# A change to a kernel

A Trainium2 kernel in raw Bass. Each change is traced through the code before it is run; then its result is given, and at the end why.

## The inputs

From the reference program:

~~~python
kernel_name = 'mk_adaln_d2_jaxref_r8_ba14d4'
~~~

The reference program's inputs, by name, type and shape:

~~~text
L0_attn_x: float32 [32, 256, 128]
L0_attn_Wq: float32 [128, 128]
L0_attn_Wk: float32 [128, 128]
L0_attn_Wv: float32 [128, 128]
L0_attn_Wo: float32 [128, 128]
L0_attn_ln_g: float32 [128]
L0_attn_ln_b: float32 [128]
L0_attn_head_scales: float32 [8]
L0_attn_head_dirs: float32 [8, 3]
L0_ffn_gate_w: bfloat16 [32, 128]
L0_ffn_bias: float32 [32]
L0_ffn_W1: bfloat16 [32, 128, 64]
L0_ffn_W3: bfloat16 [32, 128, 64]
L0_ffn_W2: bfloat16 [32, 64, 128]
L0_ffn_sw1: bfloat16 [64, 128]
L0_ffn_sw3: bfloat16 [64, 128]
L0_ffn_sw2: bfloat16 [128, 64]
L0_c: float32 [32, 128]
L0_wmod: float32 [128, 768]
L1_attn_Wk: float32 [128, 128]
L1_attn_bk: float32 [128]
L1_attn_Wq: float32 [128, 128]
L1_attn_bq: float32 [128]
L1_attn_Wv: float32 [128, 128]
L1_attn_bv: float32 [128]
L1_attn_Wbeta: float32 [16, 128]
L1_attn_bbeta: float32 [16]
L1_attn_conv_k: float32 [128, 4]
L1_attn_conv_q: float32 [128, 4]
L1_attn_conv_v: float32 [128, 4]
L1_attn_rms_w: float32 [8]
L1_attn_Wout: float32 [128, 128]
L1_attn_bout: float32 [128]
L1_ffn_norm_scale: float32 [128]
L1_ffn_w_router: float32 [8, 128]
L1_ffn_w_up: float32 [8, 704, 128]
L1_ffn_w_down: float32 [8, 128, 352]
L1_c: float32 [32, 128]
L1_wmod: float32 [128, 768]
~~~

## The kernel

This version passes the check below. Parts that the changes do not touch are left out, as marked.

~~~python
from contextlib import ExitStack
import numpy as np
import concourse.bass as bass
from concourse import mybir
F32 = mybir.dt.float32
BF16 = mybir.dt.bfloat16
U32 = mybir.dt.uint32
ALU = mybir.AluOpType
ACT = mybir.ActivationFunctionType
AX = mybir.AxisListType
B, T, D = 32, 256, 128
N = B * T
LN_EPS = 1e-5
RMS_EPS = 1e-6
CH = 512
NCH = N // CH
BPC = CH // T
H0, DH0 = 8, 16
GROUPS, PER = 2, 4
SLOT = 32
KB = T // SLOT
NEG = -1e30
SCALE0 = 1.0 / DH0 ** 0.5
GEO_D = 3
E0, I0, K0, CAP = 32, 64, 4, 2 * 512 * 4 // 32
H1, DH1, CONV = 16, 8, 4
# ... lines 27 to 33 stand in the diff
    f = {}
    f["ident"] = np.eye(128)
    f["center"] = np.eye(128) - 1.0 / 128
    f["mean"] = np.full((128, 128), 1.0 / 128)
    half = DH0 // 2
    inv = (1.0 / np.float32(10000.0) ** (np.arange(0, DH0, 2, dtype=np.float32) / np.float32(DH0))).astype(np.float32)
    freqs = np.outer(np.arange(T, dtype=np.float32), inv).astype(np.float32).astype(np.float64)
    cos, sin = np.zeros((128, T)), np.zeros((128, T))
    for i in range(128):
        cos[i] = np.cos(freqs[:, i % half])
        sin[i] = np.sin(freqs[:, i % half]) * (-1 if i % DH0 < half else 1)
    f["rope"] = np.concatenate([cos, sin], axis=1)
# ... lines 46 to 60 left out
    for half in range(2):
        f[f"head_sum{half}"] = (h[:, None] == (m % H1)[None, :]) & (m // H1 == half)[None, :]
# ... lines 63 to 70 left out
    f["iota"] = np.broadcast_to(np.arange(TILES1, dtype=np.float64), (128, TILES1))
# ... lines 72 to 75 left out
    f["choice_row"] = 128.0 * (tile + choice * (N // 128) + 1.0).reshape(1, -1) + p[:, None]
    f = {k: np.ascontiguousarray(v, dtype=np.float32) for k, v in f.items()}
    b = {}
    b["spread_bf"] = (p % (2 * SLOT) < SLOT)[:, None] & (slot[:, None] == slot[None, :])
    late = slot[:, None] < np.arange(2 * SLOT)[None, :]
    own, none = np.where(late, NEG, 0.0), np.zeros((128, SLOT))
    b["mask_pair"] = np.concatenate([own, none, own[:, 0:SLOT]], axis=1)
    b["mask_turned"] = np.tile(np.where(slot[:, None] > np.arange(SLOT)[None, :], NEG, 0.0), (1, 2))
    b = {k: np.ascontiguousarray(v, dtype=np.float32) for k, v in b.items()}
# ... lines 85 to 96 left out
class Scope(ExitStack):
# ... lines 98 to 101 left out
    def sb(self, name, shape, dt=F32):
        return self.enter_context(self.nc.sbuf_tensor(f"{self.name}_{name}", shape, dt))
    def ps(self, name, shape=(128, 512), dt=F32):
        return self.enter_context(self.nc.psum_tensor(f"{self.name}_{name}", list(shape), dt))
    def sems(self, names, tag=""):
        made = {n: self.nc.alloc_semaphore(f"{self.name}_{n}{tag}") for n in names.split()}
        self.taken += made.values()
        return Named(made)
# ... lines 110 to 113 left out
    def block(self, drain=True):
        while Scope.retired:
            self.nc.clear_and_free_semaphores(Scope.retired.pop())
        return self.enter_context(self.nc.Block(no_gpsimd_drain=not drain))
# ... lines 118 to 122 left out
def refine_roots(nc, dve, y, t, v, made, at):
    if at:
        dve.wait_ge(made, at)
    nc.vector.scalar_tensor_tensor(t, y, Rstd.CUBE, y, ALU.mult, ALU.mult).then_inc(made, 1)
    dve.wait_ge(made, at + 1)
    nc.vector.tensor_tensor(t, t, v, ALU.mult).then_inc(made, 1)
    dve.wait_ge(made, at + 2)
    nc.vector.scalar_tensor_tensor(t, t, -1.25 / Rstd.CUBE, t, ALU.add, ALU.mult).then_inc(made, 1)
    dve.wait_ge(made, at + 3)
    nc.vector.scalar_tensor_tensor(y, t, 1.875, y, ALU.add, ALU.mult).then_inc(made, 1)
    dve.wait_ge(made, at + 4)
    nc.vector.scalar_tensor_tensor(t, y, -0.5, y, ALU.mult, ALU.mult).then_inc(made, 1)
    dve.wait_ge(made, at + 5)
    nc.vector.tensor_tensor(t, t, v, ALU.mult).then_inc(made, 1)
    dve.wait_ge(made, at + 6)
    nc.vector.scalar_tensor_tensor(y, t, 1.5, y, ALU.add, ALU.mult).then_inc(made, 1)
# ... lines 139 to 142 left out
def load_phase(nc, dram, g):
# ... lines 144 to 146 left out
    with Scope(nc, "load") as s:
        rows = s.sb("rows", [128, 4, PAR, TILES, D])
# ... lines 149 to 169 left out
        c = s.sems("ln_in stats moments v guess newton shift c_in wmod0_in wmod1_in tables_in tables_bf_in silu_done"
                   " mod_done mod_read abs_done sign_done sign_scaled mod_ready")
        k = [s.sems("rows_in0 rows_in1 rows_in2 rows_in3 unit by_channel modulated by_token unit2 by_channel2 xn x_turned passed", par) for par in range(PAR)]
        block = s.block()
        x_rows = dram["x"].rearrange("b t c -> (b t) c")
        cols = lambda i, par: bass.ds(i * (PAR * CH) + par * CH, CH)
        both = range(PAR)
# ... lines 177 to 258 left out
        def _(act):
            def modulate(i):
                for par in both:
# ... lines 262 to 265 left out
                    for j in range(BPC):
                        b = batch(i, par, j)
                        last = nc.scalar.activation(h[:, i % 3, par, j * T:(j + 1) * T], channel[par][:, j * T:(j + 1) * T],
                                                    ACT.Identity, scale=g.mod[:, 0, 1, bass.ds(b, 1)],
# ... lines 270 to 300 left out
        def _(dve):
# ... lines 302 to 346 left out
            def modulation(layer):
# ... lines 348 to 350 left out
                for part in range(2):
                    nc.vector.tensor_scalar(g.mod[:, layer, 3 * part + 1, :], g.mod[:, layer, 3 * part + 1, :],
                                            1.0, None, ALU.add)
                    gate = g.mod[:, layer, 3 * part + 2, :]
# ... lines 355 to 402 left out
WIDE = tuple(T - SLOT * n for n in range(KB))
# ... lines 404 to 407 left out
PAIRS, HALF = PER // 2, 2 * SLOT
PAIR_OFF = [SLOT * (2 * (n // 2) * (n // 2 + 1) + n % 2 * (2 * (n // 2) + 2)) for n in range(KB + 1)]
def attention_phase(nc, dram, g):
    with Scope(nc, "attn") as s:
# ... lines 412 to 430 left out
        turned = s.sb("turned", [128, GROUPS, KB * T])
# ... lines 432 to 440 left out
        k = s.sems("w_in cleared signed ones share_ready qk_made v_made rows_made crossed sines straight qk_ready q_diag v_turned"
# ... lines 442 to 444 left out
        by_unit = [s.sems("made max_read exped", n) for n in range(NU + 1)]
# ... lines 446 to 449 left out
        both = range(GROUPS)
# ... lines 451 to 466 left out
        def _(pe):
# ... lines 468 to 487 left out
            def scores(b, par, u):
# ... lines 489 to 493 left out
                for n, c, size in odd:
                    for gr, side, rows, out in quarters:
                        two = S[out, gr, c - size:c + size].rearrange("p (n j) -> p n j", n=2)
                        nc.tensor.matmul(two[:, :, size - 2 * SLOT:size], g.t("spread_bf")[rows, out],
                                         g.t("mask_pair")[rows, :].rearrange("p (n j) -> p n j", n=2),
                                         start=n == odd[0][0], stop=False, skip_group_check=True,
                                         tile_position=(HALF * gr, HALF * side))
                for n, c, size in UNITS[u]:
                    for gr, side, rows, out in quarters:
                        seen = SLOT * (n + 1) if n in TRIMMED else size
                        last = nc.tensor.matmul(S[out, gr, c:c + seen], q_diag[rows, par, n, of_side[side]], kk[rows, par, 0:seen],
                                                start=False, stop=n == UNITS[u][-1][0], skip_group_check=True,
                                                tile_position=(HALF * gr, HALF * side))
                last.then_inc(by_unit[u].made, 1)
            def geo(b, par, u, parts):
# ... lines 509 to 514 left out
                for group in (starts[0:2], starts[2:]):
                    apart = group[1] - group[0] if len(group) == 2 else SLOT
                    for gr, side, rows, out in quarters:
                        if group:
                            own = S[out, gr, group[0]:group[0] + len(group) * apart].rearrange("p (n j) -> p n j", n=len(group))
                            nc.tensor.matmul(own[:, :, 0:SLOT], g.t("spread_bf")[rows, out],
                                             g.t("mask_turned")[rows, 0:len(group) * SLOT].rearrange("p (n j) -> p n j", j=SLOT),
                                             start=u != C and group[0] == starts[0], stop=False, skip_group_check=True,
                                             tile_position=(HALF * gr, HALF * side))
# ... lines 524 to 528 left out
                last.then_inc(by_unit[u].made, 1)
# ... lines 530 to 581 left out
        def _(act):
            act.wait_ge(k.cleared, 3)
            def geo_exps(b, u, parts):
                S = buffer(b, u)
                act.wait_ge(by_unit[u].made, b + 1)
# ... lines 587 to 605 left out
            def gate(b):
# ... lines 607 to 627 left out
        def _(dve):
# ... lines 629 to 638 left out
            def front_moving(b, par):
# ... lines 640 to 644 left out
                if b > 1:
                    dve.wait_ge(by_unit[B_].made, b - 1)
                nc.vector.scalar_tensor_tensor(query_rows[:, par, :], q_rows_ps[:, 0:T], g.t("row_cap")[:, 0:1], run_max[:, :],
                                               ALU.min, ALU.mult).then_inc(k.moving, 1)
            def read_max(b, u):
                S = buffer(b, u)
                dve.wait_ge(by_unit[C if u == 2 else u].made, b + 1)
# ... lines 652 to 720 left out
        def _(pool):
# ... lines 722 to 741 left out
            def rotate(b, par):
# ... lines 743 to 747 left out
                if b > 1:
                    pool.wait_ge(k.rows_made, b - 1)
                    pool.wait_ge(k.q_diag, b - 1)
                    for u in (1, 2):
                        pool.wait_ge(by_unit[u].made, b - 1)
# ... lines 753 to 758 left out
            def spread_queries(b, par):
                pool.wait_ge(k.qk_ready, b + 1)
                if b > 1:
                    for u in (1, 2):
                        pool.wait_ge(by_unit[u].made, b - 1)
# ... lines 764 to 769 left out
            def spread_keys(b, par):
                pool.wait_ge(k.keys_copied, b + 1)
                if b > 1:
                    pool.wait_ge(by_unit[B_].made, b - 1)
# ... lines 774 to 808 left out
TILES = CH // 128
ROW = D + E0
def route_phase(nc, dram, g):
# ... lines 812 to 817 left out
    with Scope(nc, "route") as s:
# ... lines 819 to 822 left out
        before = s.sb("before", [128, 128], BF16)
# ... lines 824 to 833 left out
        rows = s.sb("rows", [128, 2, SIDE, ROW])
# ... lines 835 to 857 left out
        c = s.sems("w_in experts_in zeroed consts cleared zero_out centered squared var var_turned v guess newton inv unit modulated"
                   " logits turned score rows_read route mask placed counted owned slot spread off by_slot slots_added"
                   " slots_done held tail by_slot_rest")
        rows_out = [s.sems("rows_out", n).rows_out for n in range(2)]
# ... lines 862 to 868 left out
        half = lambda par: slice(par * CH, (par + 1) * CH)
# ... lines 870 to 892 left out
        def _(pe):
# ... lines 894 to 906 left out
            def score_and_turn(i):
# ... lines 908 to 914 left out
                last.then_inc(c.turned, 1)
# ... lines 916 to 962 left out
        def _(act):
# ... lines 964 to 980 left out
            def copy_rows(i):
                act.wait_ge(c.turned, i + 1)
                if i > 1:
                    act.wait_ge(rows_out[i % 2], 16 * (i // 2))
                nc.scalar.activation(rows[:, i % 2, :, 0:D], var[:, :].rearrange("p (j c) -> p j c", c=D), ACT.Copy).then_inc(c.rows_read, 1)
# ... lines 986 to 1030 left out
        def _(dve):
# ... lines 1032 to 1035 left out
            nc.vector.tensor_copy(before[:, :], g.t("before")).then_inc(c.consts, 1)
# ... lines 1037 to 1126 left out
            nc.vector.tensor_scalar(free[:, :], held[:, 0, :], -1.0, 1.0, ALU.mult, ALU.add).then_inc(c.tail, 1)
            nc.vector.scalar_tensor_tensor(held[:, 1, :], held[:, 2, :], 128.0, held[:, 1, :], ALU.mult, ALU.add)\
                .then_inc(c.tail, 1)
            dve.wait_ge(c.tail, 2)
            nc.vector.scalar_tensor_tensor(held[:, 1, :], free[:, :], g.t("past"), held[:, 1, :], ALU.mult, ALU.add)\
                .then_inc(c.tail, 1)
            dve.wait_ge(c.tail, 3)
            nc.vector.tensor_copy(g.slot_token[:, :], held[:, 1, :])
def experts_phase(nc, dram, g):
    LAST = E0 // PAR - 1
    AHEAD = 8
    with Scope(nc, "exp") as s:
# ... lines 1139 to 1142 left out
        rows = s.sb("rows", [128, E0 * ROW])
        y = s.sb("y", [128, E0 * D])
        xgT = s.sb("xgT", [128, PAR, 128])
        gate = s.sb("gate", [I0, PAR, 128])
        hid = s.sb("hid", [I0, PAR, 128])
        gate_s = s.sb("gate_s", [I0, CH])
        hid_s = s.sb("hid_s", [I0, CH])
        turned = s.ps("turned")
        up = [s.ps(f"up{n}") for n in range(2)]
        down = [s.ps(f"down{n}") for n in range(2)]
        gate_ps, val_ps, shared = s.ps("gate_ps"), s.ps("val_ps"), s.ps("shared")
        c = s.sems("sw_ready w13 w2 turned x_copied up gate hid down y up_s gate_s hid_s shared x_done added0 added1")
        gathered = [s.sems("gathered", n).gathered for n in range(LAST + 1)]
# ... lines 1156 to 1177 left out
        def _(pe):
            def turn(i):
                pe.wait_ge(gathered[i], 16 * PAR)
                pe.wait_ge(c.x_copied, i)
# ... lines 1182 to 1184 left out
                last.then_inc(c.turned, 1)
            def make_up(i):
                pe.wait_ge(c.x_copied, i + 1)
                if i > 1:
                    pe.wait_ge(c.hid, i - 1)
# ... lines 1190 to 1194 left out
                last.then_inc(c.up, 1)
            def make_down(i):
                pe.wait_ge(c.hid, i + 1)
# ... lines 1198 to 1202 left out
                last.then_inc(c.down, 1)
            def shared_up(i):
                pe.wait_ge(c.hid_s, i)
                nc.tensor.matmul(gate_ps[0:I0, :], sw[:, 0, :], g.xnT[:, chunk(i)], start=True, stop=True)
                nc.tensor.matmul(val_ps[0:I0, :], sw[:, 1, :], g.xnT[:, chunk(i)], start=True, stop=True).then_inc(c.up_s, 1)
# ... lines 1208 to 1227 left out
        def _(act):
            def copy_x(i):
                act.wait_ge(c.turned, i + 1)
                act.wait_ge(c.up, i)
                nc.scalar.activation(xgT[:, :, :].rearrange("p n t -> p (n t)"), turned[:, 0:PAR * 128], ACT.Copy).then_inc(c.x_copied, 1)
            def silu(i):
                act.wait_ge(c.up, i + 1)
                act.wait_ge(c.hid, i)
                nc.scalar.activation(gate[:, :, :].rearrange("p n t -> p (n t)"), up[i % 2][0:I0, 0:PAR * 128], ACT.Silu)\
                    .then_inc(c.gate, 1)
            def shared_silu(i):
                act.wait_ge(c.up_s, i + 1)
                act.wait_ge(c.hid_s, i)
                nc.scalar.activation(gate_s[:, :], gate_ps[0:I0, :], ACT.Silu).then_inc(c.gate_s, 1)
            nc.scalar.activation(sw2[:, :], g.sw2_bf[:, :], ACT.Copy).then_inc(c.sw_ready, 1)
            nc.scalar.activation(w2[:, :, :], g.w2_bf[:, :, :], ACT.Copy).then_inc(c.w2, 1)
# ... lines 1244 to 1251 left out
        def _(dve):
            nc.vector.tensor_copy(sw[:, :, :], g.sw_bf[:, :, :]).then_inc(c.sw_ready, 1)
            nc.vector.tensor_copy(w13[:, :, :], g.w13_bf[:, :, :]).then_inc(c.w13, 1)
            def hidden(i):
                dve.wait_ge(c.gate, i + 1)
                dve.wait_ge(c.down, i)
                nc.vector.tensor_tensor(hid[:, :, :].rearrange("p n t -> p (n t)"), gate[:, :, :].rearrange("p n t -> p (n t)"),
                                        up[i % 2][0:I0, PAR * 128:2 * PAR * 128], ALU.mult).then_inc(c.hid, 1)
            def output(i):
                dve.wait_ge(c.down, i + 1)
# ... lines 1262 to 1265 left out
            def shared_hidden(i):
                dve.wait_ge(c.gate_s, i + 1)
                dve.wait_ge(c.shared, i)
                nc.vector.tensor_tensor(hid_s[:, :], gate_s[:, :], val_ps[0:I0, :], ALU.mult).then_inc(c.hid_s, 1)
# ... lines 1270 to 1287 left out
GT = 8
def project_phase(nc, dram, g):
# ... lines 1290 to 1294 left out
    with Scope(nc, "proj") as s:
# ... lines 1296 to 1319 left out
        made = [s.ps(f"made{n}") for n in range(4)]
        sums = s.ps("sums", (128, 512))
        wide = s.ps("wide")
        c = s.sems("w_in wide zeroed picks stats moments norm_v own guess newton shift length inv_made scale_made"
                   " tap_sum v_ready")
        k = [s.sems("rows_even rows_odd summed turned x_added x_even x_odd by_token unit by_channel modulated made0 made1 made2 made3"
# ... lines 1326 to 1330 left out
        both = range(PAR)
# ... lines 1332 to 1376 left out
        def _(pe):
            def turn(i):
                for par in both:
# ... lines 1380 to 1384 left out
                    last.then_inc(k[par].turned, 1)
# ... lines 1386 to 1398 left out
            def make_k(i):
                for par in both:
# ... lines 1401 to 1403 left out
                    nc.tensor.matmul(made[par][:, :], w[:, 0, :], moving(i, par), start=True, stop=True).then_inc(k[par].made0, 1)
# ... lines 1405 to 1435 left out
            def widen(i, n):
# ... lines 1437 to 1445 left out
                for half in halves:
                    for par in both:
                        last = nc.tensor.matmul(widened(n, par)[:, half * T:(half + 1) * T], pick[group(n, par), half, :],
                                                inv[group(n, par), :], start=True, stop=True,
                                                tile_position=(group(n, par).start, 0))
# ... lines 1451 to 1556 left out
        def _(dve):
# ... lines 1558 to 1575 left out
            def add_experts(i):
                for par in both:
                    dve.wait_ge(k[par].turned, i + 1)
# ... lines 1579 to 1666 left out
        def _(pool):
# ... lines 1668 to 1705 left out
            def step(i):
                if i == -2:
                    sum_rows(0)
                    weights()
                    for half in halves:
                        nc.gpsimd.tensor_scalar(pick[:, half, :].rearrange("p (h d) -> p h d", d=DH1),
                                                g.t("by_head")[:, :, None].to_broadcast([128, HEADS, DH1]),
                                                g.t("of_half")[:, half:half + 1], None, ALU.mult).then_inc(c.picks, 1)
# ... lines 1714 to 1724 left out
def delta_phase(nc, dram, g):
    COLS = B * DH1
    HALF = B // 2
    PAIRS = T // 2
    BODY = 2 * GT
    BODIES = T // BODY
    QUAD = 4
# ... lines 1732 to 1737 left out
    with Scope(nc, "delta") as s:
# ... lines 1739 to 1750 left out
        k = s.sems("zeroed product overlap cut less pairs_ready b_in v_rows v_in k_rows q_rows scaled A m3 m3_last out_made evac")
        by_half = [s.sems("m1 u m2 W", h) for h in range(2)]
# ... lines 1753 to 1775 left out
        def late(i, n):
            return not isinstance(i, int) or n > 0
        @block.tensor
        def _(pe):
# ... lines 1780 to 1796 left out
            def outputs(quad, parity):
# ... lines 1798 to 1801 left out
                for half in range(2):
                    for j in range(4):
                        last = nc.tensor.matmul(out_ps[parity][SLOT * j:SLOT * j + SLOT, 0:QUAD * B], g.t(f"head_sum{half}"),
                                                m3[:, parity, :, 4 * half + j, :], start=half == 0, stop=half == 1,
                                                tile_position=(0, SLOT * j))
# ... lines 1807 to 1826 left out
        def _(act):
            def rates(i, group):
# ... lines 1829 to 1831 left out
                first = BODY * i + GT * group
                nc.scalar.activation(b_ps[group % 2][:, 0:GT * B].rearrange("p (t b) -> p t b", b=B),
                                     by_token(g.bT, first, GT), ACT.Copy).then_inc(k.b_in, 1)
            def rows_of_values(group):
                if group > 1:
                    act.wait_ge(k.v_in, group - 1)
                nc.scalar.activation(v_rows[:, group % 2], by_token(g.vT, GT * group, GT), ACT.Copy).then_inc(k.v_rows, 1)
            def rows_of_keys(group):
# ... lines 1840 to 1842 left out
                nc.scalar.activation(k_rows[:, group % 2], by_token(g.kT, GT * group, GT), ACT.Copy).then_inc(k.k_rows, 1)
            def rows_of_queries(group):
# ... lines 1845 to 1847 left out
                nc.scalar.activation(q_rows[:, group % 2], by_token(g.qT, GT * group, GT), ACT.Copy).then_inc(k.q_rows, 1)
# ... lines 1849 to 1858 left out
            def scale(step):
# ... lines 1860 to 1862 left out
                nc.scalar.activation(sW[:, step % RING, :], W[:, step % RING].rearrange("p d b -> p (d b)"), ACT.Copy,
                                     scale=g.t("step")[:, bass.ds(step, 1)]).then_inc(k.scaled, 1)
# ... lines 1865 to 1985 left out
        def _(pool):
# ... lines 1987 to 1993 left out
            def body(i):
                for t in range(BODY):
# ... lines 1996 to 2004 left out
                    if t % QUAD == QUAD - 1:
# ... lines 2006 to 2011 left out
                        first = t // QUAD % 2 * QUAD
# ... lines 2013 to 2016 left out
def mix_phase(nc, dram, g):
# ... lines 2018 to 2028 left out
    with Scope(nc, "mix") as s:
# ... lines 2030 to 2045 left out
        rows = s.sb("rows", [128, 2, PAR, TILES, K1, ROW1])
# ... lines 2047 to 2058 left out
        before = s.sb("before", [128, 128], BF16)
# ... lines 2060 to 2064 left out
        first = s.sb("first", [128, SIDE])
# ... lines 2066 to 2082 left out
        c = s.sems("w_in w_ready x_first x_rest up_in up_scaled down_in consts picks region filled spare_in fills_in table ids_made"
                   " heads heads_read row_sums sums_read norm_v guess newton shift stats moments narrow narrow_out"
                   " logits scored route mask placed counted owned ranked exp named slots")
        k = [s.sems("sq0 wide on out_made mixed x_added by_token unit by_channel modulated sq2 turned rows_read skipped",
                    par) for par in range(PAR)]
        sent = list(s.sems("sent0 sent1 sent2").values())
        block = s.block(drain=False)
        cols = lambda i, par: bass.ds(i * (PAR * CH) + par * CH, CH)
        both = range(PAR)
# ... lines 2092 to 2094 left out
        def _(sp):
# ... lines 2096 to 2099 left out
            sp.dma_start(g.w_up[:, :, :], dram["w_up"]).then_inc(c.up_in, 16)
            sp.dma_start(g.w_down[:, :, :], dram["w_down"].rearrange("h e p d -> h (e p) d")).then_inc(c.down_in, 16)
# ... lines 2102 to 2105 left out
            for e in range(E1):
                end = nc.sync.value_load(filled_to[0:1, e:e + 1], min_val=0, max_val=E1 * CAP1)
                sp.dma_start(g.rows1[bass.ds(end, 128), :], fill[:, e, :]).then_inc(c.fills_in, 16)
# ... lines 2109 to 2112 left out
        def _(pe):
            def sum_heads(i):
# ... lines 2115 to 2118 left out
                for par in both:
                    pe.wait_ge(k[par].sq0, i + 1)
                    for r in range(TILES):
                        first = par * TILES + r
# ... lines 2123 to 2157 left out
            def router_and_rows(i):
                if i > 0:
                    pe.wait_ge(c.counted, i)
                for par in both:
# ... lines 2162 to 2169 left out
                    last.then_inc(k[par].turned, 1)
# ... lines 2171 to 2220 left out
        def _(act):
# ... lines 2222 to 2226 left out
            def narrow(i):
# ... lines 2228 to 2231 left out
                nc.scalar.activation(inv_t[:, :], narrow_ps, ACT.Copy).then_inc(c.narrow_out, 1)
# ... lines 2233 to 2250 left out
            def modulate(i, par):
                act.wait_ge(k[par].by_channel, i + 1)
                if i > 0:
                    act.wait_ge(k[par].turned, i)
# ... lines 2255 to 2267 left out
            def copy_rows(i, par):
                if par == 0:
                    act.wait_ge(c.newton, ROOT * (i + 4))
                act.wait_ge(k[par].turned, i + 1)
# ... lines 2272 to 2283 left out
            def scale_up(n):
# ... lines 2285 to 2287 left out
                nc.scalar.activation(some, some, ACT.Copy, scale=per_channel[:, 2:3]).then_inc(c.up_scaled, 1)
# ... lines 2289 to 2317 left out
        def _(dve):
            nc.vector.tensor_copy(before[:, :], g.t("before")).then_inc(c.consts, 1)
# ... lines 2320 to 2324 left out
            def roots(run, heads, norm, rms):
                some = slice(RMS.start if rms is not None else NORM.start if norm is not None else HEAD.start,
# ... lines 2327 to 2365 left out
            def add_mixed(i):
                dve.wait_ge(c.x_first if i == 0 else c.x_rest, 16)
                for par in both:
                    dve.wait_ge(k[par].mixed, i + 1)
                    for j in range(BPC):
                        b = i * (PAR * BPC) + par * BPC + j
                        x = g.keptT[:, bass.ds(b * T, T)]
                        last = nc.vector.scalar_tensor_tensor(x, mixed[:, par, j * T:(j + 1) * T],
                                                              g.mod[:, 1, 2, bass.ds(b, 1)], x, ALU.mult, ALU.add)
# ... lines 2375 to 2385 left out
            def skip(i):
                for par in both:
                    dve.wait_ge(k[par].modulated, i + 1)
                    dve.wait_ge(k[par].by_token, i + 1)
                    for j in range(BPC):
                        b = i * (PAR * BPC) + par * BPC + j
                        x = g.keptT[:, bass.ds(b * T, T)]
                        last = nc.vector.scalar_tensor_tensor(x, h4[:, par, j * T:(j + 1) * T],
                                                              g.mod[:, 1, 5, bass.ds(b, 1)], x, ALU.mult, ALU.add)
                    last.then_inc(k[par].skipped, 1)
            def choose(i):
                then = Chain(dve, c.route, ROUTE, i)
                for par in both:
                    dve.wait_ge(k[par].turned, i + 1)
# ... lines 2400 to 2402 left out
                def first_best(scores, n):
# ... lines 2404 to 2413 left out
                    then(nc.vector.tensor_reduce(first[:, :], tied[:, :, :], AX.X, ALU.max))
                    then(nc.vector.tensor_tensor(onehot[:, :, n, :], tied[:, :, :], first[:, :, None].to_broadcast([128, SIDE, E1]),
# ... lines 2416 to 2448 left out
            def tile_table():
# ... lines 2450 to 2458 left out
                table(nc.vector.tensor_tensor(past[:, :, :], g.t("iota")[:, :, None].to_broadcast([128, TILES1, E1]),
                                              ends[:, None, :].to_broadcast([128, TILES1, E1]), ALU.is_ge))
                table(nc.vector.tensor_reduce(of_tile[:, :], past[:, :, :], AX.X, ALU.add))
                table(nc.vector.tensor_scalar(g.tile_expert[:, :], of_tile[:, :], E1 - 1.0, None, ALU.min), wait=False)
                table(nc.vector.tensor_tensor(past[:, :, :], past[:, :, :], jump[:, None, :].to_broadcast([128, TILES1, E1]), ALU.mult))
# ... lines 2464 to 2497 left out
        def _(pool):
# ... lines 2499 to 2511 left out
            def send(i):
                first = i * SIDE
                if i > 1:
                    for n, done in enumerate(sent):
                        pool.wait_ge(done, 16 * sent_by((i - 1) * SIDE * K1, n))
                nc.gpsimd.tensor_copy(rows[:, i % 2, :, :, :, D:D + 1].bitcast(U32).rearrange("p a j n w -> p (a j n) w"),
                                      ids[:, first:first + SIDE, :].rearrange("p t c -> p (t c)")[:, :, None]).then_inc(c.named, 1)
                pool.wait_ge(c.ranked, i + 1)
                nc.gpsimd.tensor_copy(slot[:, first * K1:(first + SIDE) * K1], place_of[:, :, :].rearrange("p j c -> p (j c)"))\
# ... lines 2521 to 2524 left out
                for par in both:
                    pool.wait_ge(k[par].rows_read, i + 1)
                    for j in range(TILES):
                        for n in range(K1):
                            at = (first + par * TILES + j) * K1 + n
                            if at >= FLIGHT:
                                pool.wait_ge(sent[at % FLIGHT], 16 * (at // FLIGHT))
                            nc.gpsimd.indirect_dma_start(g.rows1, bass.IndirectOffsetOnAxis(slot[:, at:at + 1], 0),
                                                         rows[:, i % 2, par, j, n, :], None).then_inc(sent[at % FLIGHT], 16)
            for i in range(0, LAST + 1):
                send(i)
            pool.wait_ge(c.up_scaled, PIECES)
# ... lines 2537 to 2558 stand in the diff
            for n in range(TILES1):
                row = nc.sync.value_load(g.tile_row[0:1, n:n + 1], min_val=0, max_val=E1 * CAP1 + (E1 - 1) * 128)
                if n >= RING:
                    sp.wait_ge(ring[n % RING].sent, 16 * (n // RING))
                sp.dma_start(xg[:, n % RING, :], g.rows1[bass.ds(row, 128), :]).then_inc(ring[n % RING].loaded, 16)
        @block.gpsimd
        def _(pool):
            for n in range(TILES1):
                pool.wait_ge(k[n % 2].y, n // 2 + 1)
                nc.gpsimd.indirect_dma_start(g.choice_rows, bass.IndirectOffsetOnAxis(xg[:, n % RING, D:D + 1].bitcast(U32), 0),
                                             y[:, n % RING, :], None).then_inc(ring[n % RING].sent, 16)
            for u in range(RING):
                pool.wait_ge(ring[u].sent, 16 * ((TILES1 - 1 - u) // RING + 1))
        @block.tensor
        def _(pe):
            def turn(n):
                par = n % 2
                pe.wait_ge(ring[n % RING].loaded, 16 * (n // RING + 1))
                if n >= 2:
                    pe.wait_ge(k[par].x_copied, n // 2)
# ... lines 2579 to 2606 stand in the diff
                if n + AHEAD < TILES1:
                    turn(n + AHEAD)
                if n < TILES1:
                    up(n)
                if n >= BEHIND:
                    down(n - BEHIND)
        @block.scalar
        def _(act):
            def copy_x(n):
                par = n % 2
                act.wait_ge(k[par].turned, n // 2 + 1)
                if n >= 4:
                    act.wait_ge(k[par].val, n // 2 - 1)
                nc.scalar.activation(xgT[:, n % 4, :], x_ps[par][:, 0:128], ACT.Copy).then_inc(k[par].x_copied, 1)
            def bring_gate(n):
# ... lines 2622 to 2628 stand in the diff
                act.wait_ge(k[par].gate, n // 2 + 1)
# ... lines 2630 to 2635 stand in the diff
            for n in range(TILES1):
                if n + AHEAD < TILES1:
                    bring_gate(n + AHEAD)
                    copy_x(n + AHEAD)
# ... lines 2640 to 2656 stand in the diff
                    .then_inc(k[par].hid, 1)
            def output(n):
                par = n % 2
                dve.wait_ge(k[par].down, n // 2 + 1)
                if n >= RING:
                    dve.wait_ge(ring[n % RING].sent, 16 * (n // RING))
                nc.vector.tensor_scalar(y[:, n % RING, :], y_ps[par][:, 0:D], xg[:, n % RING, D + 1:D + 2], None, ALU.mult)\
                    .then_inc(k[par].y, 1)
            for n in range(AHEAD):
                bring_val(n)
            for n in range(TILES1 + BEHIND):
                if n + AHEAD < TILES1:
                    bring_val(n + AHEAD)
                if n < TILES1:
# ... lines 2671 to 2673 left out
def combine_phase(nc, dram, g, out):
    DEEP = 4
    with Scope(nc, "comb") as s:
        rows = s.sb("rows", [128, DEEP, K1, TILES, D])
# ... lines 2678 to 2682 left out
        k = s.sems("mixed turned y back copied")
        rows_in = list(s.sems("in0 in1 in2 in3").values())
        sent = list(s.sems("out0 out1 out2 out3").values())
        block = s.block()
        out_rows = out.rearrange("b t c -> (b t) c")
        chunk = lambda c, first=0: bass.ds(first + c * CH, CH)
# ... lines 2689 to 2697 left out
        def _(pe):
            def turn(c):
# ... lines 2700 to 2704 left out
                last.then_inc(k.turned, 1)
# ... lines 2706 to 2719 left out
        def _(act):
            for c in range(NCH):
# ... lines 2722 to 2724 left out
                nc.scalar.activation(done[:, c % DEEP].rearrange("p r c -> p (r c)"), by_row[c % 2][:, :], ACT.Copy).then_inc(k.copied, 1)
# ... lines 2726 to 2730 left out
        def _(dve):
            def add(c):
                dve.wait_ge(rows_in[c % DEEP], 32 * (c // DEEP + 1))
                if c > 1:
                    dve.wait_ge(k.turned, c - 1)
                nc.vector.tensor_tensor(mixed[:, c % 2], rows[:, c % DEEP, 0], rows[:, c % DEEP, 1], ALU.add).then_inc(k.mixed, 1)
            def gate(c):
                dve.wait_ge(k.turned, c + 1)
                if c > 1:
                    dve.wait_ge(k.back, c - 1)
                for j in range(BPC):
                    b = c * BPC + j
                    here = lambda ap: ap.rearrange("c (r p) -> c r p", r=TILES)[:, :, j * 128 // BPC:(j + 1) * 128 // BPC]
                    last = nc.vector.scalar_tensor_tensor(here(y[:, c % 2, :]), here(by_channel[c % 2][:, :]),
                                                          g.mod[:, 1, 5, bass.ds(b, 1)],
                                                          g.keptT[:, bass.ds(b * T, T)].rearrange("c (p r) -> c r p", r=TILES),
                                                          ALU.mult, ALU.add)
                last.then_inc(k.y, 1)
            for c in range(NCH + 1):
                if c < NCH:
                    add(c)
                if c > 0:
                    gate(c - 1)
def launch_arrays(inputs):
# ... lines 2755 to 2757 left out
    out["tables"] = np.concatenate(list(f.values()), 1)
    out["tables_bf"] = np.concatenate(list(bf.values()), 1)
# ... lines 2760 to 2763 left out
    out["ln"] = np.stack([a["L0_attn_ln_g"], a["L0_attn_ln_b"]], 1)
    def packed(w):
        return w.reshape((GROUPS, PER, DH0) + w.shape[1:]).swapaxes(0, 1).reshape(w.shape)
    wq, wk, wv = (a[f"L0_attn_W{n}"] for n in "qkv")
    out["w_attn"] = np.stack([w.T for w in (wq, wk, packed(wv))], 1)
    to_head = np.arange(H0).reshape(GROUPS, PAIRS, 2).swapaxes(1, 2)
    out["wo"] = a["L0_attn_Wo"].T.reshape(H0, DH0, D)[to_head.reshape(-1)].reshape(D, D)
    dirs = np.zeros((H0, DH0, 2, GROUPS, HALF), np.float32)
# ... lines 2772 to 2777 left out
    out["dirs"] = dirs.reshape(128, 2, 128)
    out["hs"] = np.repeat(a["L0_attn_head_scales"][to_head].reshape(2 * GROUPS, 1, PAIRS), SLOT, 1).reshape(D, PAIRS)
    out["gate_w"] = a["L0_ffn_gate_w"].T
    out["gate_bias"] = a["L0_ffn_bias"][None, :]
    out["sw13"] = np.stack([a["L0_ffn_sw1"].T, a["L0_ffn_sw3"].T], 1)
    out["sw2"] = a["L0_ffn_sw2"].T
    out["w13"] = np.concatenate([a["L0_ffn_W1"], a["L0_ffn_W3"]], 2).transpose(1, 0, 2)
    out["w2"] = a["L0_ffn_W2"].transpose(1, 0, 2)
    out["w1_qkv"] = np.stack([a[f"L1_attn_W{n}"].T for n in "kqv"], 1)
    out["w_beta"] = a["L1_attn_Wbeta"].T
    out["b1"] = np.stack([a[f"L1_attn_b{n}"] for n in "kqv"] + [np.repeat(a["L1_attn_bbeta"], DH1)], 1)
    out["taps"] = np.stack([a[f"L1_attn_conv_{n}"] for n in "kqv"], 1)
    out["v_taps"] = a["L1_attn_conv_v"].T.reshape(1, -1)
    at = np.arange(D)
    channel = DH1 * (at % H1) + 4 * (at // H1 % 2) + at // SLOT
# ... lines 2793 to 2802 stand in the diff
    cols, nf = table_columns(f)
    cols_bf, nb = table_columns(bf)
    with ExitStack() as ctx:
        g = Shared()
        g.tab = ctx.enter_context(nc.sbuf_tensor("tables_sb", [128, nf], F32))
        g.tab_bf = ctx.enter_context(nc.sbuf_tensor("tables_bf_sb", [128, nb], BF16))
        def t(name):
            if name in cols:
                return g.tab[:, cols[name][0]:cols[name][1]]
            return g.tab_bf[:, cols_bf[name][0]:cols_bf[name][1]]
        g.t = t
        g.mod = ctx.enter_context(nc.sbuf_tensor("mod", [128, 2, 6, B], F32))
        g.xT = ctx.enter_context(nc.sbuf_tensor("xT", [128, N], F32))
        g.xnT = ctx.enter_context(nc.sbuf_tensor("xnT", [128, N], F32))
        g.slot_token = ctx.enter_context(nc.sbuf_tensor("slot_token", [128, E0], U32))
        g.rows = nc.dram_tensor("rows", (N + CAP, ROW), F32, kind="Internal").ap()
# ... lines 2819 to 2822 left out
        first_experts = ctx.enter_context(ExitStack())
        held = lambda name, shape: first_experts.enter_context(nc.sbuf_tensor(name, shape, BF16))
        g.w13_bf, g.w2_bf = held("w13_bf", [128, E0, 2 * I0]), held("w2_bf", [I0, E0, D])
        g.sw_bf, g.sw2_bf = held("sw_bf", [128, 2, I0]), held("sw2_bf", [I0, D])
        route_phase(nc, dram, g)
        experts_phase(nc, dram, g)
        first_experts.close()
        g.kT, g.vT = g.xT, g.xnT
        rates = ctx.enter_context(ExitStack())
        g.qT = rates.enter_context(nc.sbuf_tensor("qT", [128, N], F32))
        g.bT = rates.enter_context(nc.sbuf_tensor("bT", [128, N], F32))
        project_phase(nc, dram, g)
        delta_phase(nc, dram, g)
# ... lines 2836 to 2842 stand in the diff
        g.choice_rows = nc.dram_tensor("choice_rows", (K1 * N + 2 * E1 * 128, D), F32, kind="Internal").ap()
        mix_phase(nc, dram, g)
        ffn_phase(nc, dram, g)
        combine_phase(nc, dram, g, out)
        while Scope.retired:
            nc.clear_and_free_semaphores(Scope.retired.pop())
        nc.all_engine_barrier()
def kernel(**inputs):
    import concourse.bacc as bacc
    from concourse.bass_utils import run_bass_kernel_spmd
# ... lines 2853 to 2859 left out
~~~

## The check

Each version is built for the chip and then run in the instruction-level simulator with its race detector on. The run must end, and the outputs must be finite and agree with the reference within bounds. A version can fail by a data race, a semaphore race, a deadlock, NaN or inf, wrong values, a read of memory that it has not written, or a refusal by the build. The simulator fills memory that was never written with NaN and refuses most reads of bytes that still belong to an earlier tile. The race detector takes semaphore waits and drains, with what follows from them, as order. Queue order serves between TensorE's matmuls and transposes, except in the row-tile case below; on another engine it does not order a compute instruction's write after an earlier compute instruction's read, whatever the distance. It also counts as data races, when nothing orders them, two engines on one PSUM bank and 32-partition quadrant, reads included; two matmuls from different row tiles of one tiling mode into one bank and quadrant; and two Pool instructions in which different Q7 cores both read or both write the same 16 partitions, the cores being counted from each operand's start partition. A wait on an engine's compute instruction covers its earlier compute instructions. Most reads of SBUF or PSUM bytes last written under another tensor's name are refused, padding included.

## Change 1, to the kernel above

~~~diff
--- before.py
+++ after.py
@@ -27,7 +27,8 @@
 E1, HID, K1 = 8, 352, 2
 TILES1 = K1 * N // 128 + E1 - 1
 CAP1, ROW1 = N + 128, 128 + 4
-HC = [(0, 128), (128, 128), (256, 96)]
+MAIN, SPLIT = 256, 320
+DOWN = 4
 def constants():
     p = np.arange(128)
     quad, slot = p // SLOT, p % SLOT
@@ -2537,22 +2538,26 @@
             for n, done in enumerate(sent):
                 pool.wait_ge(done, 16 * sent_by((LAST + 1) * SIDE * K1, n))
 def ffn_phase(nc, dram, g):
-    P = len(HC)
     RING = 16
     AHEAD = 2
     BEHIND = 2
-    WIDE = P * 128
+    WIDE = MAIN + 128
+    GATE = HID + 96
     with Scope(nc, "ffn") as s:
         xg = s.sb("xg", [128, RING, ROW1])
         y = s.sb("y", [128, RING, D])
-        w_up = s.sb("w_up", [128, 4, 2, WIDE])
+        w_up = s.sb("w_up", [128, 4, 2 * HID])
         xgT = s.sb("xgT", [128, 4, 128])
         sg = s.sb("sg", [128, 2, WIDE])
         hid = s.sb("hid", [128, 4, WIDE])
         x_ps, val_ps, gate_ps, y_ps = ([s.ps(f"{n}{par}") for par in range(2)] for n in ("x", "val", "gate", "y"))
         ring = [s.sems("loaded sent", n) for n in range(RING)]
         padded = s.sems("padded").padded
-        k = [s.sems("w_val w_gate turned x_copied gate val sg hid down y", par) for par in range(2)]
+        k = [s.sems("w_val w_gate turned x_copied gate val sg tail hid down y", par) for par in range(2)]
+        late = slice(MAIN, WIDE)
+        wide_tail = (slice(64, 128), slice(0, 64))
+        tail_from = (slice(0, 32), slice(64, 96))
+        tail_to = (slice(32, 64), slice(96, 128))
         block = s.block(drain=False)
         @block.sync
         def _(sp):
@@ -2579,28 +2584,50 @@
                 nc.tensor.transpose(x_ps[par][:, 0:128], xg[:, n % RING, 0:D], g.t("ident")).then_inc(k[par].turned, 1)
             def up(n):
                 par = n % 2
+                w, x = w_up[:, n % 4, :], xgT[:, n % 4, :]
                 pe.wait_ge(k[par].x_copied, n // 2 + 1)
-                for half, brought, out, made, read in ((1, k[par].w_gate, gate_ps[par], k[par].gate, k[par].sg),
-                                                       (0, k[par].w_val, val_ps[par], k[par].val, k[par].hid)):
-                    pe.wait_ge(brought, n // 2 + 1)
-                    if n >= 2:
-                        pe.wait_ge(read, n // 2)
-                    for p in range(P):
-                        last = nc.tensor.matmul(out[:, 128 * p:128 * p + 128], w_up[:, n % 4, half, 128 * p:128 * p + 128],
-                                                xgT[:, n % 4, :], start=True, stop=True)
-                    last.then_inc(made, 1)
+                pe.wait_ge(k[par].w_gate, n // 2 + 1)
+                pe.wait_ge(k[par].w_val, n // 2 + 1)
+                if n >= 2:
+                    pe.wait_ge(k[par].tail, n // 2)
+                for p in range(2):
+                    nc.tensor.matmul(gate_ps[par][:, 128 * p:128 * p + 128], w[:, GATE + 128 * p:GATE + 128 * p + 128], x,
+                                     start=True, stop=True)
+                if par == 0:
+                    last = nc.tensor.matmul(gate_ps[par][:, late], w[:, SPLIT:GATE], x, start=True, stop=True)
+                else:
+                    nc.tensor.matmul(gate_ps[par][0:64, late], w[:, SPLIT + 64:GATE], x, start=True, stop=True, tile_position=(0, 0))
+                    last = nc.tensor.matmul(gate_ps[par][64:128, late], w[:, SPLIT:SPLIT + 64], x, start=True, stop=True,
+                                            tile_position=(0, 64))
+                last.then_inc(k[par].gate, 1)
+                if n >= 2:
+                    pe.wait_ge(k[par].hid, n // 2)
+                for p in range(2):
+                    last = nc.tensor.matmul(val_ps[par][:, 128 * p:128 * p + 128], w[:, 128 * p:128 * p + 128], x, start=True, stop=True)
+                if par == 0:
+                    if n + 1 < TILES1:
+                        pe.wait_ge(k[1].x_copied, n // 2 + 1)
+                        pe.wait_ge(k[1].w_val, n // 2 + 1)
+                        if n >= 2:
+                            pe.wait_ge(k[1].hid, n // 2)
+                        nc.tensor.matmul(val_ps[1][wide_tail[1], late], w_up[:, (n + 1) % 4, MAIN:SPLIT], xgT[:, (n + 1) % 4, :],
+                                         start=True, stop=True, tile_position=(0, 0))
+                    last = nc.tensor.matmul(val_ps[0][wide_tail[0], late], w[:, MAIN:SPLIT], x, start=True, stop=True,
+                                            tile_position=(0, 64))
+                last.then_inc(k[par].val, 1)
             def down(n):
                 par = n % 2
                 e = nc.tensor.value_load(g.tile_expert[0:1, n:n + 1], min_val=0, max_val=E1 - 1)
                 pe.wait_ge(k[par].hid, n // 2 + 1)
                 if n >= 2:
                     pe.wait_ge(k[par].y, n // 2)
-                for p in range(P):
+                for p in range(3):
                     last = nc.tensor.matmul(y_ps[par][:, 0:D], hid[:, n % 4, 128 * p:128 * p + 128],
-                                            g.w_down[:, bass.ds(e * P + p, 1), :].rearrange("h o d -> h (o d)"),
-                                            start=p == 0, stop=p == P - 1)
+                                            g.w_down[:, bass.ds(e * DOWN + (p if p < 2 else 2 + par), 1), :]
+                                            .rearrange("h o d -> h (o d)"),
+                                            start=p == 0, stop=p == 2)
                 last.then_inc(k[par].down, 1)
-            pe.wait_ge(padded, 1)
+            pe.wait_ge(padded, 2)
             for n in range(AHEAD):
                 turn(n)
             for n in range(TILES1 + BEHIND):
@@ -2622,7 +2649,7 @@
                 e = nc.scalar.value_load(g.tile_expert[0:1, n:n + 1], min_val=0, max_val=E1 - 1)
                 if n >= 4:
                     act.wait_ge(k[n % 2].gate, n // 2 - 1)
-                nc.scalar.activation(w_up[:, n % 4, 1, 0:HID], g.w_up[:, bass.ds(e * 2 + 1, 1), :].rearrange("c o h -> c (o h)"),
+                nc.scalar.activation(w_up[:, n % 4, HID:2 * HID], g.w_up[:, bass.ds(e * 2 + 1, 1), :].rearrange("c o h -> c (o h)"),
                                      ACT.Copy).then_inc(k[n % 2].w_gate, 1)
             def silu(n):
                 par = n % 2
@@ -2630,6 +2657,10 @@
                 if n >= 2:
                     act.wait_ge(k[par].hid, n // 2)
                 nc.scalar.activation(sg[:, par, :], gate_ps[par][:, 0:WIDE], ACT.Silu).then_inc(k[par].sg, 1)
+                act.wait_ge(k[par].val, n // 2 + 1)
+                nc.scalar.activation(val_ps[par][tail_to[par], late], gate_ps[par][tail_from[par], late], ACT.Copy)\
+                    .then_inc(k[par].tail, 1)
+            act.wait_ge(padded, 2)
             for n in range(AHEAD):
                 bring_gate(n)
                 copy_x(n)
@@ -2640,17 +2671,19 @@
                 silu(n)
         @block.vector
         def _(dve):
-            nc.vector.memset(w_up[:, :, :, HID:WIDE], 0.0).then_inc(padded, 1)
+            for par in range(2):
+                nc.vector.memset(val_ps[par][tail_from[par], late], 0.0).then_inc(padded, 1)
             def bring_val(n):
                 e = nc.vector.value_load(g.tile_expert[0:1, n:n + 1], min_val=0, max_val=E1 - 1)
                 if n >= 4:
                     dve.wait_ge(k[n % 2].val, n // 2 - 1)
-                nc.vector.tensor_copy(w_up[:, n % 4, 0, 0:HID], g.w_up[:, bass.ds(e * 2, 1), :].rearrange("c o h -> c (o h)"))\
+                nc.vector.tensor_copy(w_up[:, n % 4, 0:HID], g.w_up[:, bass.ds(e * 2, 1), :].rearrange("c o h -> c (o h)"))\
                     .then_inc(k[n % 2].w_val, 1)
             def hidden(n):
                 par = n % 2
                 dve.wait_ge(k[par].sg, n // 2 + 1)
                 dve.wait_ge(k[par].val, n // 2 + 1)
+                dve.wait_ge(k[par].tail, n // 2 + 1)
                 if n >= 4:
                     dve.wait_ge(k[par].down, n // 2 - 1)
                 nc.vector.tensor_tensor(hid[:, n % 4, :], sg[:, par, :], val_ps[par][:, 0:WIDE], ALU.mult)\
@@ -2793,10 +2826,15 @@
     out["w1_out"] = a["L1_attn_Wout"].T[channel]
     out["cols1"] = np.stack([np.tile(a["L1_attn_rms_w"], H1)[channel], a["L1_attn_bout"], a["L1_ffn_norm_scale"]], 1)
     out["router"] = a["L1_ffn_w_router"].T
-    out["w_up"] = a["L1_ffn_w_up"].reshape(E1 * 2, HID, D).transpose(2, 0, 1)
-    down = np.zeros((E1, len(HC) * 128, D), np.float32)
-    down[:, :HID] = a["L1_ffn_w_down"].transpose(0, 2, 1)
-    out["w_down"] = down.reshape(E1, len(HC), 128, D).transpose(2, 0, 1, 3)
+    up = a["L1_ffn_w_up"].reshape(E1, 2, HID, D)
+    gate = np.concatenate([up[:, 1, SPLIT:], up[:, 1, MAIN:SPLIT], up[:, 1, :MAIN]], 1)
+    out["w_up"] = np.stack([up[:, 0], gate], 1).reshape(E1 * 2, HID, D).transpose(2, 0, 1)
+    rows = a["L1_ffn_w_down"].transpose(0, 2, 1)
+    down = np.zeros((E1, DOWN, 128, D), np.float32)
+    down[:, 0], down[:, 1] = rows[:, 0:128], rows[:, 128:MAIN]
+    for par, (first, second) in enumerate(((64, 32), (0, 96))):
+        down[:, 2 + par, first:first + 64], down[:, 2 + par, second:second + 32] = rows[:, MAIN:SPLIT], rows[:, SPLIT:]
+    out["w_down"] = down.transpose(2, 0, 1, 3)
     return {k: np.ascontiguousarray(v) for k, v in out.items()}
 def build(nc, dram, out):
     f, bf = constants()
@@ -2836,7 +2874,7 @@
         rates.close()
         g.keptT = g.xT
         g.w_up = ctx.enter_context(nc.sbuf_tensor("w_up_sb", [128, E1 * 2, HID], F32))
-        g.w_down = ctx.enter_context(nc.sbuf_tensor("w_down_sb", [128, E1 * len(HC), D], F32))
+        g.w_down = ctx.enter_context(nc.sbuf_tensor("w_down_sb", [128, E1 * DOWN, D], F32))
         g.tile_row = ctx.enter_context(nc.sbuf_tensor("tile_row", [128, TILES1], mybir.dt.int32))
         g.tile_expert = ctx.enter_context(nc.sbuf_tensor("tile_expert", [128, TILES1], mybir.dt.int32))
         g.rows1 = nc.dram_tensor("rows1", (E1 * CAP1 + E1 * 128, ROW1), F32, kind="Internal").ap()
~~~

### Trace

1. The hunks, in order.
- Constants: `HC` goes; `MAIN, SPLIT = 256, 320` and `DOWN = 4` come.
- ffn setup: `w_up` becomes [128, 4, 704], `GATE` = 448, `WIDE` = 384, a semaphore `tail` per parity, and four partition slices.
- PE: `up` is rewritten over `gate_ps`, `val_ps`, `w_up`, `xgT`; `down` picks block `e * DOWN + ...`; `padded` is awaited at 2.
- ACT: `bring_gate` writes columns 352:704; `silu` gains a PSUM-to-PSUM copy; a wait on `padded` is added.
- DVE: the `w_up` memset becomes two `val_ps` memsets; `bring_val` writes 0:352; `hidden` waits on `tail`.
- Host: `w_up` gate rows are reordered and `w_down` gets four blocks per expert. `g.w_down` grows to 32 blocks.

2. Column layout of `w_up`. Columns 0:352 are val. The host concatenates gate 320:352, 256:320, 0:256, so in the tile gate 320:352 sits at 352:384, gate 256:320 at 384:448 and gate 0:256 at 448:704. The highest column read is 448 + 256 = 704, the tile's end. All 704 columns are written by `bring_val` and `bring_gate`, so the removed padding memset leaves no unwritten read.

3. Rows of the late third. Parity 0: `w[:, SPLIT:GATE]` gives partitions 0-31 val 320:352, 32-63 gate 320:352, 64-127 gate 256:320. Parity 1: partitions 0-63 come from 384:448, gate 256:320; partitions 64-127 from 320:384, being val 320:352 at 64-95 and gate 320:352 at 96-127. The copy moves `tail_from` (0-31, or 64-95) to `tail_to` (32-63, or 96-127) in `val_ps`, which aligns val 320:352 with its gate. `wide_tail` (64-127, or 0-63) gets val 256:320 from `MAIN:SPLIT`, aligned with gate 256:320. Each element has its right partner.

4. The rest of the late rows. `tail_from` in `val_ps` is zeroed by the memset, so `hid` there is silu(val) * 0 = 0. Host blocks: parity 0 puts 64 rows at 64 and 32 rows at 32; parity 1 at 0 and 96. Unused rows are zero. This matches step 3, and `2 + par` selects the block; the greatest index is 7*4+3 = 31 of 32. The DRAM array is [128, 8, 4, 128], and the printed load `"h e p d -> h (e p) d"` gives [128, 32, 128], equal to `g.w_down`.

5. Do the zeros survive later matmuls with `start=True` in the same bank? The main matmuls write columns 0:256 on all partitions; late matmuls write only `wide_tail`. The Trainium skill's PSUM page says that `first_mm` clears bits over the bank and written quadrants, not data, and VectorE then reads the old data. No matmul here accumulates in `val_ps`, so bits do not matter. ACT writes only `tail_to`. The zeros last through all 135 tiles.

6. Is every `val_ps` byte written before `hidden` reads 128 x 384? Parity 0: memset 0-31, copy 32-63, matmul 64-127. Parity 1: matmul 0-63, memset 64-95, copy 96-127. Yes. The memset-to-read order on DVE has no direct wait, but PE waits `padded` at 2 before its first matmul and `hidden` waits `val`, so it follows from waits.

7. The early write into the other parity's bank: `up(n)` for even n writes `val_ps[1]` for tile n+1. At n=2 it waits `k[1].hid` at 1, which is `hidden(1)`, the last reader. `hidden(1)` waited `tail` at 1, so ACT's write of tile 1 to that bank is also over. At n=66 the wait is 33: odd tiles 1 to 65 are 33 tiles. At n=134, n+1 = 135 is not below TILES1 = 128 + 7, so it is skipped. Tile n+1's inputs are awaited with `x_copied` and `w_val` at n//2+1, right for parity 1.

8. Other bank sharing. `gate_ps[par]` is rewritten after `tail` at n//2; the copy follows the silu on ACT and its increment covers both reads. `val_ps[par]` is written after `hid` at n//2. ACT writes `val_ps` only after `val` at n//2+1, which covers PE's earlier writes including the early one for odd tiles. `hidden` waits `tail` before reading. No two engines meet in one bank and quadrant. The two 64-column tiles share row tile 0 with K=128, so queue order serves between TensorE instructions.

9. Are weight and x slots reused too soon? The gate matmul now reads val columns 320:352; `up` waits `w_val` before it. `bring_val(n)` waits `val` of tile n-4, incremented after that tile's gate matmuls and after its early val read. `bring_gate(n)` waits `gate` of tile n-4, and val matmuls read only 0:320. `copy_x(n)` waits `val` of n-4, which follows both reads of `xgT`. All closed.

10. Does the new coupling form a cycle? First trips: `up(0)` needs `copy_x(1)` and `bring_val(1)`, both in preludes; `turn(1)` is in PE's prelude. ACT's `silu(0)` then waits `val[0]` at 1, made by `up(0)`. The tail copy follows, then `hidden(0)`. `up(1)` needs nothing later. `up(2)` needs `hidden(1)`, hence `silu(1)`, `up(1)` and `copy_x(3)`, whose `turn(3)` is issued in PE iteration 1.

11. Middle trip, `up(66)`: it needs `hidden(65)`. DVE before it needs `bring_val(67)`, waiting `val` of tile 63, and earlier outputs, at most up to 63, whose `down(63)` PE issues in iteration 65. `hidden(65)` itself needs `down(61)`, issued in iteration 63. ACT before `silu(65)` does `bring_gate(67)` and `copy_x(67)`, needing tile 63's `gate`/`val` and `turn(67)` of iteration 65. None needs PE past iteration 65. Lines 2671 to 2673, with DVE's call order, are left out; either order of `hidden(65)` and `output(63)` is satisfied by iteration 65. At the tail, `down(133)` and `down(134)` need only `hidden` of those tiles and earlier `y`.

12. Legality. The memsets are fp32 in PSUM at partitions 0 and 64. The ACT copy is fp32 PSUM to PSUM, starting at 0 or 64 and writing at 32 or 96, all quadrant starts. Outputs at partitions 0 and 64 match column positions 0 and 64, as the Trainium skill's TensorE page demands. `hidden` still has one PSUM input. The eight PSUM tensors remain one bank each.

13. Space and semaphores. `g.w_down` grows by 8*128*4 = 4096 bytes per partition; `w_up` in ffn shrinks from 12288 to 11264. The net is +3072 in ffn and +4096 in mix. Mix's total cannot be formed, as its allocations are largely left out. Two more semaphores are taken; nothing printed suggests that they run out.

14. Forecast: a pass. The riskiest access is the early write of `val_ps[1]` inside an even tile, closed by `pe.wait_ge(k[1].hid, n // 2)` together with `dve.wait_ge(k[par].tail, n // 2 + 1)`. The remaining doubt is the unseen space in the mix phase.

Verdict before the run: it passes the check (chance of passing: 87 in 100).

### Result

The version passed the check. It also gave the right result on a Trainium2 chip.

## Why change 1 passed

A near version failed with a data race:

~~~text
PsumBankConflict: PSUM bank conflict (core 0): Activation WRITE(ffn_val0) and the earlier PE WRITE(ffn_val0) both use PSUM bank 2, partitions 32-63, and nothing orders them: the earlier instruction is PE instruction #8674 and engine Activation is only synchronized with PE instructions through #8672.
Prior Instruction I-29055 :  PE Matmult out=[dt.float32@ffn_val0_set+128:[[512, 128], [1, 128]]] in=[dt.float32@ffn_xgT_set:[[512, 128], [1, 128]], dt.float32@ffn_w_up_set+128:[[2816, 128], [1, 128]]] start_tensor_calc=True stop_tensor_calc=True tile_size=(128, 128) tile_position=(0, 0) 
[cut]
~~~

From that version to this one:

~~~diff
--- before.py
+++ after.py
@@ -2658,4 +2658,5 @@
                     act.wait_ge(k[par].hid, n // 2)
                 nc.scalar.activation(sg[:, par, :], gate_ps[par][:, 0:WIDE], ACT.Silu).then_inc(k[par].sg, 1)
+                act.wait_ge(k[par].val, n // 2 + 1)
                 nc.scalar.activation(val_ps[par][tail_to[par], late], gate_ps[par][tail_from[par], late], ACT.Copy)\
                     .then_inc(k[par].tail, 1)
@@ -2682,6 +2683,6 @@
                 par = n % 2
                 dve.wait_ge(k[par].sg, n // 2 + 1)
+                dve.wait_ge(k[par].val, n // 2 + 1)
                 dve.wait_ge(k[par].tail, n // 2 + 1)
-                dve.wait_ge(k[par].val, n // 2 + 1)
                 if n >= 4:
                     dve.wait_ge(k[par].down, n // 2 - 1)
~~~

The weak spot is the tail copy: ACT writes `val_ps[par][tail_to[par], late]`, while PE writes columns 0:256 of the same PSUM bank on all 128 partitions. The addresses differ, but the PSUM page of the Trainium skill sets the rule by bank and 32-partition quadrant. The message counts the same way: "PSUM bank 2, partitions 32-63".

In the passing version `act.wait_ge(k[par].val, n // 2 + 1)` stands before the copy. `val` is incremented by the last val matmul of the tile. For an odd tile the early matmul into `val_ps[1]` is issued before that in PE's stream, so it is covered too.

The near version lacks that line. Its ACT had waited only for `k[par].gate`, whose increment sits on the late gate matmul. That fits the message: ACT is synchronised "through #8672", and the prior instruction #8674 writes `ffn_val0_set+128`, reading `ffn_w_up_set+128`. It is the `p = 1` val matmul, two instructions later, over all partitions. The message names the parity-0 pair only; the parity-1 copy to partitions 96-127 would likely race likewise, not run. PE's next write to the bank waits for `hid`, which follows `tail`, so the other direction is closed. How the near version behaves on a chip is not run.

The trace in hindsight. The forecast was right. Step 8 decided it: "ACT writes `val_ps` only after `val` at n//2+1, which covers PE's earlier writes including the early one for odd tiles". Step 14 ranked the early write as riskiest; the near run shows the ACT wait to be needed.

Step 1 is false in "four partition slices": `late` is a column slice, 256 to 384, and `wide_tail`, `tail_from` and `tail_to` are three pairs, six partition slices.

The result settles the space doubt of step 13 and, in step 12, the ACT copy between quadrants, which that step closed without a stated rule. Step 11 touched the left-out lines with DVE's call order and step 13 the left-out mix allocations. No second fault was named.

To carry over. When a change lets a second engine write part of a PSUM tensor that matmuls fill, check that its wait covers the last matmul into that bank and quadrant, other columns included, and not just the producer of the data it copies.
